# Block 0 of the attention re-planned around paired token tiles, with extra early row buffers and spread-out scatters in the expert phase

A Trainium2 kernel in Tile, reviewed for correctness before it was run.

## The reference

~~~python
import numpy as np
import jax
import jax.numpy as jnp
def _softmax(x, axis=-1):
    return jax.nn.softmax(x, axis=axis)
def _gelu(x):
    return jax.nn.gelu(x, approximate=True)
def _silu(x):
    return jax.nn.silu(x)
def _sigmoid(x):
    return jax.nn.sigmoid(x)
def _layernorm(x, axis=-1, eps=1e-05):
    m = jnp.mean(x, axis=axis, keepdims=True)
    v = jnp.var(x, axis=axis, keepdims=True)
    return (x - m) / jnp.sqrt(v + eps)
def _scatter_add(tgt, idx, src, axis=0):
    return tgt.at[idx].add(src)
def _segment_sum(src, seg, n):
    return jax.ops.segment_sum(src, seg, n)
kernel_name = 'mk_adaln_d1_jaxref_r8_efa4a6'
def setup_inputs(seed: int=0):
    np.random.seed(seed)
    _w = jnp.asarray
    def _L0_attn_setup():
        import jax, jax.numpy as jnp
        import numpy as np
        HEADS = 16
        DIM_HEAD = 128
        SCALE = 16.0
        EPS = 1e-05
        def _layernorm(x, g):
            mu = jnp.mean(x, axis=-1, keepdims=True)
            var = jnp.mean((x - mu) ** 2, axis=-1, keepdims=True)
            return (x - mu) * jax.lax.rsqrt(var + EPS) * g
        def _l2norm(t):
            return t * jax.lax.rsqrt(jnp.sum(t * t, axis=-1, keepdims=True) + 1e-12)
        key = jax.random.key(seed)
        ks = jax.random.split(key, 5)
        B, N, dim = (2, 256, 256)
        hidden = HEADS * DIM_HEAD
        x = jax.random.normal(ks[0], (B, N, dim), dtype=jnp.float32)
        g_norm = jnp.ones((dim,), dtype=jnp.float32)
        Wq = jax.random.normal(ks[1], (dim, hidden), dtype=jnp.float32) * dim ** (-0.5)
        Wkv = jax.random.normal(ks[2], (dim, 2 * DIM_HEAD), dtype=jnp.float32) * dim ** (-0.5)
        Wout = jax.random.normal(ks[3], (hidden, dim), dtype=jnp.float32) * hidden ** (-0.5)
        g_out = jnp.ones((dim,), dtype=jnp.float32)
        return {'x': x, 'g_norm': g_norm, 'Wq': Wq, 'Wkv': Wkv, 'Wout': Wout, 'g_out': g_out}
    _L0_attn_in = _L0_attn_setup()
    def _L0_ffn_setup():
        import jax, jax.numpy as jnp
        import numpy as np
        H = 256
        I = 176
        E = 8
        K = 2
        B, S = (4, 256)
        def _moe(x, router_w, w1, w2):
            b, s, h = x.shape
            xf = x.reshape(-1, h)
            T = xf.shape[0]
            logits = xf @ router_w.T
            topk_vals, topk_idx = jax.lax.top_k(logits, K)
            topk_w = jax.nn.softmax(topk_vals, axis=-1)
            exp_id = topk_idx.reshape(-1)
            exp_w = topk_w.reshape(-1)
            order = jnp.argsort(exp_id)
            x_sorted = xf[order // K]
            counts = jnp.bincount(exp_id, length=E).astype(jnp.int32)
            y1 = jax.lax.ragged_dot(x_sorted, jnp.swapaxes(w1, 1, 2), counts)
            gate, up = jnp.split(y1, 2, axis=-1)
            y_act = jax.nn.silu(gate) * up
            y2 = jax.lax.ragged_dot(y_act, jnp.swapaxes(w2, 1, 2), counts)
            inv = jnp.argsort(order)
            y_pairs = y2[inv] * exp_w[:, None]
            y = y_pairs.reshape(T, K, h).sum(axis=1)
            return y.reshape(b, s, h)
        key = jax.random.key(seed)
        k1, k2, k3, k4 = jax.random.split(key, 4)
        x = jax.random.normal(k1, (B, S, H), dtype=jnp.float32)
        router_w = jax.random.normal(k2, (E, H), dtype=jnp.float32) * 0.02
        w1 = jax.random.normal(k3, (E, 2 * I, H), dtype=jnp.float32) * 0.02
        w2 = jax.random.normal(k4, (E, H, I), dtype=jnp.float32) * 0.02
        return {'x': x, 'router_w': router_w, 'w1': w1, 'w2': w2}
    _L0_ffn_in = _L0_ffn_setup()
    _L0_c = _w((lambda *s: np.random.randn(*s).astype(np.float32) * 0.05)(2, 256))
    _L0_wmod = _w((lambda *s: np.random.randn(*s).astype(np.float32) * 0.05)(256, 6 * 256) * 256 ** (-0.5))
    _d = {'L0_attn_x': _L0_attn_in['x'], 'L0_attn_g_norm': _L0_attn_in['g_norm'], 'L0_attn_Wq': _L0_attn_in['Wq'], 'L0_attn_Wkv': _L0_attn_in['Wkv'], 'L0_attn_Wout': _L0_attn_in['Wout'], 'L0_attn_g_out': _L0_attn_in['g_out'], 'L0_ffn_router_w': _L0_ffn_in['router_w'], 'L0_ffn_w1': _L0_ffn_in['w1'], 'L0_ffn_w2': _L0_ffn_in['w2'], 'L0_c': _L0_c, 'L0_wmod': _L0_wmod}
    _x0 = _d['L0_attn_x']
    _d['L0_attn_x'] = jax.random.normal(jax.random.fold_in(jax.random.key(seed), 1), (2, 1024, 256), dtype=_x0.dtype)
    del _x0
    return _d
def reference(L0_attn_x, L0_attn_g_norm, L0_attn_Wq, L0_attn_Wkv, L0_attn_Wout, L0_attn_g_out, L0_ffn_router_w, L0_ffn_w1, L0_ffn_w2, L0_c, L0_wmod):
    def _L0_attn_ref(x, g_norm, Wq, Wkv, Wout, g_out):
        import jax, jax.numpy as jnp
        import numpy as np
        HEADS = 16
        DIM_HEAD = 128
        SCALE = 16.0
        EPS = 1e-05
        def _layernorm(x, g):
            mu = jnp.mean(x, axis=-1, keepdims=True)
            var = jnp.mean((x - mu) ** 2, axis=-1, keepdims=True)
            return (x - mu) * jax.lax.rsqrt(var + EPS) * g
        def _l2norm(t):
            return t * jax.lax.rsqrt(jnp.sum(t * t, axis=-1, keepdims=True) + 1e-12)
        B, N, dim = x.shape
        xn = _layernorm(x, g_norm)
        q = xn @ Wq
        kv = xn @ Wkv
        k, v = (kv[..., :DIM_HEAD], kv[..., DIM_HEAD:])
        q = q.reshape(B, N, HEADS, DIM_HEAD).transpose(0, 2, 1, 3)
        q = q * SCALE
        q = _l2norm(q)
        k = _l2norm(k)
        s = jnp.sqrt(SCALE).astype(x.dtype)
        q = q * s
        k = k * s
        sim = jnp.einsum('bhid,bjd->bhij', q, k)
        attn = jax.nn.softmax(sim.astype(jnp.float32), axis=-1).astype(sim.dtype)
        out = jnp.einsum('bhij,bjd->bhid', attn, v)
        out = out.transpose(0, 2, 1, 3).reshape(B, N, HEADS * DIM_HEAD)
        out = out @ Wout
        return _layernorm(out, g_out)
    def _L0_ffn_ref(x, router_w, w1, w2):
        import jax, jax.numpy as jnp
        import numpy as np
        H = 256
        I = 176
        E = 8
        K = 2
        B, S = (4, 256)
        def _moe(x, router_w, w1, w2):
            b, s, h = x.shape
            xf = x.reshape(-1, h)
            T = xf.shape[0]
            logits = xf @ router_w.T
            topk_vals, topk_idx = jax.lax.top_k(logits, K)
            topk_w = jax.nn.softmax(topk_vals, axis=-1)
            exp_id = topk_idx.reshape(-1)
            exp_w = topk_w.reshape(-1)
            order = jnp.argsort(exp_id)
            x_sorted = xf[order // K]
            counts = jnp.bincount(exp_id, length=E).astype(jnp.int32)
            y1 = jax.lax.ragged_dot(x_sorted, jnp.swapaxes(w1, 1, 2), counts)
            gate, up = jnp.split(y1, 2, axis=-1)
            y_act = jax.nn.silu(gate) * up
            y2 = jax.lax.ragged_dot(y_act, jnp.swapaxes(w2, 1, 2), counts)
            inv = jnp.argsort(order)
            y_pairs = y2[inv] * exp_w[:, None]
            y = y_pairs.reshape(T, K, h).sum(axis=1)
            return y.reshape(b, s, h)
        return _moe(x, router_w, w1, w2)
    x = L0_attn_x
    mod = (_silu(L0_c) @ L0_wmod).reshape(L0_c.shape[0], 6, 1, -1)
    sa, ca, ga, sb, cb, gb = (mod[:, 0], mod[:, 1], mod[:, 2], mod[:, 3], mod[:, 4], mod[:, 5])
    ga = (2 * (ga >= 0) - 1) * jnp.maximum(jnp.abs(ga), 0.25)
    gb = (2 * (gb >= 0) - 1) * jnp.maximum(jnp.abs(gb), 0.25)
    h = _layernorm(x, axis=-1) * (1 + ca) + sa
    x = x + ga * _L0_attn_ref(h, L0_attn_g_norm, L0_attn_Wq, L0_attn_Wkv, L0_attn_Wout, L0_attn_g_out)
    h = _layernorm(x, axis=-1) * (1 + cb) + sb
    x = x + gb * _L0_ffn_ref(h, L0_ffn_router_w, L0_ffn_w1, L0_ffn_w2)
    return x
_drawn_inputs = setup_inputs
def setup_inputs(seed=0):
    import zlib
    import numpy as np
    out = dict(_drawn_inputs(seed))
    spreads = {'L0_attn_g_norm': (1.0, 0.2), 'L0_attn_g_out': (1.0, 0.2)}
    factors = {'L0_ffn_router_w': 8.0, 'L0_ffn_w1': 8.0, 'L0_ffn_w2': 8.0}
    for name, (base, spread) in spreads.items():
        noise = np.random.default_rng([zlib.crc32(name.encode()), seed]).standard_normal(out[name].shape)
        drawn = base * np.exp(spread * noise) if base else spread * noise
        out[name] = jnp.asarray(drawn.astype(out[name].dtype))
    for name, factor in factors.items():
        out[name] = (out[name] * factor).astype(out[name].dtype)
    return out
~~~

## The kernel before

This version passed the check below.

Parts that the change does not touch are left out, as marked.

~~~python
from contextlib import ExitStack, nullcontext
import concourse.bass as bass
import concourse.tile as tile
from concourse import mybir
from concourse.bass import ts
from concourse.masks import make_identity
from concourse._compat import with_exitstack
FP = mybir.dt.float32
I32 = mybir.dt.int32
AF = mybir.ActivationFunctionType
ALU = mybir.AluOpType
AX = mybir.AxisListType
PSUM = bass.MemoryType.PSUM
P = 128
EPS = 1e-5
L2_EPS = 1e-12
HEADS = 16
SCALE = 16.0
ROOT_SCALE = 4.0
FAR = -3.0e38
@with_exitstack
def tile_adaln_attention_moe(
    ctx: ExitStack,
    tc: tile.TileContext,
    x: bass.AP,
# ... lines 26 to 36 left out
):
    nc = tc.nc
    B, N, D = x.shape
    DC = D // P
    T = B * N
    NT = T // P
    TPB = N // P
    HID = wq.shape[1]
    DH = HID // HEADS
    QB = 512
    QT = QB // P
    NBLK = T // QB
    NJ = N // P
    PAIR = 2
    E = router.shape[1]
    I2 = w1.shape[2]
    I = I2 // 2
    FC = E * I // P
    IR = I - P
    TOP = 2
    SETS = ((0, (NBLK - 1) * QT), ((NBLK - 1) * QT, NT))
    def tiles_for(n):
        return (TOP * n * P + E * (P - 1)) // P
    NM = [tiles_for(t1 - t0) for t0, t1 in SETS]
    MOST = max(t1 - t0 for t0, t1 in SETS)
    xt = x.rearrange("b (t p) d -> p (b t) d", p=P)
    ot = out.rearrange("b (t p) d -> p (b t) d", p=P)
    const = ctx.enter_context(tc.tile_pool(name="const", bufs=1))
    keep = ctx.enter_context(tc.tile_pool(name="keep", bufs=1))
    xs = keep.tile([P, NT, D], FP, name="xs")
    WEIGHT, TO, BATCH, ROW = D, D + 1, D + 2, D + 4
    rows = keep.tile([P, NT, ROW], FP, name="rows")
    hT = rows[:, :, :D].rearrange("p t (c q) -> p t c q", q=P)
    chosen = keep.tile([P, NT, TOP, E], FP, name="chosen")
    share = keep.tile([P, NT], FP, name="share")
    place = keep.tile([P, NT, TOP], FP, name="place")
    place_i = keep.tile([P, NT, TOP], I32, name="place_i")
    second_to = keep.tile([P, NT], I32, name="second_to")
    at_w1 = [keep.tile([P, n], I32, name=f"at_w1_{i}") for i, n in enumerate(NM)]
    at_w2 = [keep.tile([P, n], I32, name=f"at_w2_{i}") for i, n in enumerate(NM)]
    wkv_sb = const.tile([P, DC, 2 * DH], FP, name="wkv_sb")
    wq_sb = const.tile([P, DC, HID], FP, tag="wq", name="wq_sb")
    wout_sb = const.tile([P, HEADS, D], FP, name="wout_sb")
    rt_sb = const.tile([P, DC, E], FP, name="rt_sb")
    cT_sb = const.tile([P, DC, B], FP, name="cT_sb")
    gn_col = const.tile([P, DC], FP, name="gn_col")
    wmod_sb = keep.tile([P, DC, 6 * D], FP, tag="w1", name="wmod_sb")
# ... lines 84 to 99 left out
    ident = const.tile([P, P], FP, name="ident")
    make_identity(nc, ident)
    ones = const.tile([P, P], FP, name="ones")
    nc.vector.memset(ones, 1.0)
    before = const.tile([P, P], FP, name="before")
# ... lines 105 to 107 left out
    counts = const.tile([P, NM[0]], FP, name="counts")
    minus_half = const.tile([P, QT], FP, name="minus_half")
    nc.vector.memset(minus_half, -0.5)
    rank = const.tile([P, E], FP, name="rank")
    one_ca = const.tile([P, B, D], FP, name="one_ca")
    sa = const.tile([P, B, D], FP, name="sa")
    gg = const.tile([P, B, D], FP, name="gg")
    gb = const.tile([P, B, D], FP, name="gb")
    one_cb = const.tile([P, D], FP, name="one_cb")
    sb = const.tile([P, D], FP, name="sb")
    latest = {}
    def rsqrt(out, src, scale, add):
        nc.gpsimd.tensor_scalar(out, src, scale, add, ALU.mult, ALU.add)
        latest["pool"] = nc.gpsimd.tensor_tensor(
            out, out, minus_half[:, : out.shape[1]], ALU.pow
        ).ins
    def statistics(pool, rows, n, name):
        mv = pool.tile([P, QT, 2], FP, tag="mv", name=f"mv_{name}")[:, :n, :]
        for i, row in enumerate(rows):
            st = pool.tile([P, 6], FP, tag="st", name=f"st_{name}_{i}")
            nc.vector.bn_stats(st, row)
            nc.vector.bn_aggr(mv[:, i, :], st)
        rs = pool.tile([P, QT], FP, tag="rs", name=f"rs_{name}")[:, :n]
        rsqrt(rs, mv[:, :, 1], 1.0, EPS)
        return mv, rs
    dram = ctx.enter_context(tc.tile_pool(name="dram", bufs=1, space=bass.MemoryType.DRAM))
    sorted_x = [dram.tile([n * P, ROW], FP, name=f"sorted_x{i}") for i, n in enumerate(NM)]
    results = [
        dram.tile([(TOP * (t1 - t0) + NM[i]) * P, D], FP, name=f"results{i}")
        for i, (t0, t1) in enumerate(SETS)
    ]
    class Scattered:
        def __init__(self, name):
            self.name, self.all = name, []
        def add(self, ins):
            ins = ins.ins
            tc.declare_no_dep(ins, group=self.name, reason="each writes rows of its own")
            tc.add_to_no_dep_group(self.name, ins)
            self.all.append(ins)
        def read(self, ins):
            for s in self.all:
                tc.add_manual_dep(
# ... lines 150 to 156 left out
    EARLY = 3
    mx = ctx.enter_context(tc.tile_pool(name="mx", bufs=1))
    with ExitStack() as attn:
        big = attn.enter_context(tc.tile_pool(name="big", bufs=1))
        work = attn.enter_context(tc.tile_pool(name="work", bufs=2))
        small = attn.enter_context(tc.tile_pool(name="small", bufs=4))
        ps_s = attn.enter_context(tc.tile_pool(name="ps_s", bufs=3, space=PSUM))
        ps_o = attn.enter_context(tc.tile_pool(name="ps_o", bufs=2, space=PSUM))
        ps_m = attn.enter_context(tc.tile_pool(name="ps_m", bufs=3, space=PSUM))
        gout_bc = work.tile([P, QT, D], FP, tag="proj", name="gout_bc", bufs=1)[:, 0, :]
        nc.sync.dma_start(out=gout_bc, in_=g_out.partition_broadcast(P))
        sc = small.tile([P, DC, B], FP, tag="sc", name="sc", bufs=1)
        nc.scalar.activation(sc, cT_sb, AF.Silu)
        scb = work.tile([P, DC, B, P], FP, tag="scb", name="scb", bufs=1)
        nc.vector.tensor_copy(scb, sc.unsqueeze(3).to_broadcast([P, DC, B, P]))
        def mod_row(b, lo, n, name):
            ps = ps_m.tile([P, 2 * D], FP, tag="mm", name=f"{name}_{b}")
# ... lines 174 to 186 left out
        def gate(dst, b, lo, name):
            ps = mod_row(b, lo, D, name)
            g = work.tile([P, D], FP, tag="h", name=f"g_{name}{b}")
            nc.vector.tensor_copy(g, ps[:, :D])
            mag = work.tile([P, D], FP, tag="z", name=f"mag_{name}{b}")
# ... lines 192 to 217 left out
        def clear_sorted():
            zero = work.tile([P, ROW], FP, tag="h", name="zero")
            nc.vector.memset(zero, 0.0)
            for i, (n, to) in enumerate(zip(NM, sorted_x)):
                by_tile = to.rearrange("(m p) d -> p m d", p=P)
                nc.sync.dma_start(out=by_tile, in_=zero.unsqueeze(1).to_broadcast([P, n, ROW]))
                nobody = work.tile([P, n, 1], I32, tag="z", name=f"nobody_{i}")
# ... lines 225 to 230 left out
        def load_w1():
            w1_sb = keep.tile([P, E, DC, I2], FP, tag="w1", name="w1_sb")
# ... lines 233 to 236 left out
        def load_w2():
            w2s = const.tile([P, E, 2, D], FP, tag="wq", name="w2s")
# ... lines 239 to 243 left out
        kT = big.tile([P, T], FP, name="kT")
        vs = big.tile([P, NT, DH], FP, name="vs")
        def normalised(src, n, scale, name):
            return scaled(src, n, lengths(src, n, scale, name), name)
        def lengths(src, n, scale, name):
            sq = work.tile([P, n, DH], FP, tag="sq", name=f"sq_{name}", bufs=1)
            rn = small.tile([P, n], FP, tag="rn", name=f"rn_{name}")
# ... lines 251 to 254 left out
        def scaled(src, n, rn, name):
            vn = work.tile([P, n, DH], FP, tag=f"vn{n}", name=f"vn_{name}")
# ... lines 257 to 260 left out
        z_of, kn_of = {}, {}
        def norm_in(t, h, mv, rs, i):
            b = t // TPB
            nc.vector.scalar_tensor_tensor(
                h, xs[:, t, :], mv[:, i, 0:1], one_ca[:, b, :], ALU.subtract, ALU.mult
            )
            nc.vector.scalar_tensor_tensor(
                h, h, rs[:, i : i + 1], sa[:, b, :], ALU.mult, ALU.add
            )
        def norm_again(t, h, mv, rs, i):
            z = work.tile([P, D], FP, tag="z", name=f"z_{t}")
            nc.vector.tensor_scalar(
                z, h, mv[:, i, 0:1], rs[:, i : i + 1], ALU.subtract, ALU.mult
            )
            z_of[t] = z
        def transposed(t, both):
            z = z_of.pop(t)
            tp = ps_m.tile([P, DC, P], FP, tag="mm", name=f"tp_{t}")
            for c in range(DC):
                nc.tensor.transpose(tp[:, c, :], z[:, ts(c, P)], ident)
            for c in range(DC):
                if both and c:
                    nc.vector.tensor_scalar(
                        hT[:, t, c, :], tp[:, c, :], gn_col[:, c : c + 1], None, ALU.mult
                    )
                else:
                    nc.scalar.activation(
                        hT[:, t, c, :], tp[:, c, :], AF.Copy, scale=gn_col[:, c : c + 1]
                    )
        def key_value(t, pool, tag):
            kv = pool.tile([P, 2, DH], FP, tag=tag, name=f"kv_{t}")
            for c in range(DC):
                nc.tensor.matmul(
                    kv.rearrange("p a d -> p (a d)"),
                    hT[:, t, c, :],
                    wkv_sb[:, c, :],
                    start=(c == 0),
                    stop=(c == DC - 1),
                )
            return kv
        def value(t, kv):
            nc.scalar.copy(vs[:, t, :], kv[:, 1, :])
        def key_lengths(tiles, kvs):
            rn = small.tile([P, QT], FP, tag="rn", name=f"rnk_{tiles[0]}")[:, : len(tiles)]
            for i, kv in enumerate(kvs):
                sq = work.tile([P, HG, DH], FP, tag="sq", name=f"sqk_{tiles[i]}", bufs=1)
                nc.scalar.activation(sq[:, 0, :], kv[:, 0, :], AF.Square, accum_out=rn[:, i : i + 1])
            rsqrt(rn, rn, 1.0 / ROOT_SCALE**2, L2_EPS / ROOT_SCALE**2)
            return rn
        def normalised_keys(tiles, kvs, rn):
            for i, kv in enumerate(kvs):
                kn = work.tile([P, DH], FP, tag="vn1", name=f"vnk_{tiles[i]}")
                nc.vector.tensor_scalar(kn, kv[:, 0, :], rn[:, i : i + 1], None, ALU.mult)
                kn_of[tiles[i]] = kn
        def prep_norm(t, behind=None):
            with tc.issue_after(behind) if behind else nullcontext():
                mv, rs = statistics(small, [xs[:, t, :]], 1, f"p{t}")
                h = work.tile([P, D], FP, tag="h", name=f"h_{t}")
                norm_in(t, h, mv, rs, 0)
                mv, rs = statistics(small, [h], 1, f"n{t}")
                norm_again(t, h, mv, rs, 0)
        def prep_kv(t):
            transposed(t, False)
            kv = key_value(t, ps_m, "mm")
            value(t, kv)
            normalised_keys([t], [kv], key_lengths([t], [kv]))
        def prep_key(t):
            kp = ps_m.tile([P, P], FP, tag="mm", name=f"kp_{t}")
            nc.tensor.transpose(kp, kn_of.pop(t), ident)
            nc.scalar.copy(kT[:, ts(t, P)], kp)
        HG = QB // DH
        NG = HEADS // HG
        CW = P // HG
        class Queries:
            def __init__(self, blk):
                self.blk = blk
                self.groups = []
                self.units = [(g, i) for g in range(not blk, NG) for i in range(QT)]
                self.made = []
            def make(self, pool=ps_m, tag="mm"):
                g, i = self.units.pop(0)
                q = pool.tile([P, HG, DH], FP, tag=tag, name=f"q_{self.blk}_{i}_{g}")
                for c in range(DC):
                    nc.tensor.matmul(
                        q.rearrange("p h d -> p (h d)"),
                        hT[:, self.blk * QT + i, c, :],
                        wq_sb[:, c, ts(g, QB)],
                        start=(c == 0),
                        stop=(c == DC - 1),
                    )
                self.made.append((g, i, normalised(q, HG, SCALE, f"q{self.blk}_{i}_{g}")))
            def turn(self, only_act=False):
                g, i, qn = self.made.pop(0)
                tp = ps_m.tile([P, HG, P], FP, tag="mm", name=f"qp_{self.blk}_{i}_{g}")
                for j in range(HG):
                    nc.tensor.transpose(tp[:, j, :], qn[:, j, :], ident)
                if i == 0:
                    self.group(g)
                dst = self.groups[g][:, :, ts(i, P)]
                if i % 2 and not only_act:
                    nc.vector.tensor_copy(dst, tp)
                else:
                    nc.scalar.copy(dst, tp)
            def group(self, g):
                self.groups.append(
                    big.tile([P, HG, QB], FP, tag="qT", name=f"qT_{self.blk}_{g}", bufs=NG + 1)
                )
            def head(self, h):
                return self.groups[h // HG][:, h % HG, :]
        def attention(blk, q, steps, besides):
            b = blk * QB // N
            sums, outs, probs = {}, {}, {}
            left = {h: NJ for h in range(HEADS)}
            def score(h, j):
                s = ps_s.tile([P, QB], FP, tag="s", name=f"s_{blk}_{h}_{j}")
                nc.tensor.matmul(
                    s, kT[:, ts(b * NJ + j, P)], q.head(h), start=True, stop=True
                )
                p = work.tile([P, QB], FP, tag="p", name=f"p_{blk}_{h}_{j}", bufs=4)
                nc.scalar.activation(p, s, AF.Exp)
                probs[h, j] = p
            def gather(h, j):
                p = probs.pop((h, j))
                if j == 0:
                    outs[h] = ps_o.tile([P, QB], FP, tag="o", name=f"o_{blk}_{h}")
                    sums[h] = work.tile(
                        [P, QB], FP, tag="sum", name=f"sum_{blk}_{h}", bufs=HG + 1
                    )
                    probs[h] = p
                nc.tensor.matmul(
                    outs[h], vs[:, b * NJ + j, :], p, start=(j == 0), stop=(j == NJ - 1)
                )
                if j:
                    first = probs.pop(h) if j == 1 else sums[h]
                    latest["vector"] = nc.vector.tensor_tensor(sums[h], first, p, ALU.add).ins
                if j == NJ - 1:
                    nc.scalar.copy(q.head(h), outs.pop(h))
            def close(h0):
                den = ps_m.tile([P, QB], FP, tag="mm", name=f"den_{blk}_{h0}")
                for i in range(HG):
                    nc.tensor.matmul(
                        den[i * CW : (i + 1) * CW, :],
                        ones[:, :CW],
# ... lines 404 to 407 left out
                rden = work.tile([P, QB], FP, tag="rden", name=f"rden_{blk}_{h0}", bufs=1)
                nc.vector.reciprocal(rden, den)
                spread = dram.tile([HG, QB], FP, tag="rden", name=f"spread_{blk}_{h0}", bufs=2)
                nc.sync.dma_start(out=spread, in_=rden[::CW, :])
                for i in range(HG):
                    wide = work.tile(
                        [P, QB], FP, tag="wide", name=f"wide_{blk}_{h0 + i}", bufs=HG
                    )
                    nc.sync.dma_start(out=wide, in_=spread[i, :].partition_broadcast(P))
# ... lines 417 to 419 left out
            AHEAD = 2
            for s in steps[:AHEAD]:
                score(*s)
            for n, (h, j) in enumerate(steps):
                for f in besides.pop(n, ()):
                    f()
                if n + AHEAD < len(steps):
                    score(*steps[n + AHEAD])
                gather(h, j)
                if j == 2 and h and h % HG == 0:
                    close(h - HG)
            assert not besides
            return lambda: close(HEADS - HG)
        def project(blk, q, last):
            o = work.tile([P, QT, D], FP, tag="proj", name=f"proj_{blk}", bufs=1)
            def heads(ps, i, lo, hi):
                for h in range(lo, hi):
                    nc.tensor.matmul(
                        ps,
                        q.head(h)[:, ts(i, P)],
                        wout_sb[:, h, :],
                        start=(h == 0),
# ... lines 442 to 444 left out
            ps = [ps_m.tile([P, D], FP, tag="mm", name=f"pr_{blk}_{i}") for i in range(2)]
# ... lines 446 to 452 left out
            for i in range(2, QT):
                ps = ps_m.tile([P, D], FP, tag="mm", name=f"pr_{blk}_{i}")
# ... lines 455 to 457 left out
        class Settle:
            def __init__(self, blk, o):
                self.blk, self.o = blk, o
                self.ls = keep.tile([P, QT, E], FP, tag="ls", name=f"ls_{blk}")
                self.pools(work, small, ps_m, "mm")
            def pools(self, wide, small, psum, tag):
                self.wide, self.small, self.psum, self.tag = wide, small, psum, tag
            def of_outputs(self):
# ... lines 466 to 486 left out
            def logits(self, i):
# ... lines 488 to 495 left out
                tp = self.psum.tile([P, DC, P], FP, tag=self.tag, name=f"tp2_{t}")
                for c in range(DC):
                    nc.tensor.transpose(tp[:, c, :], row[:, ts(c, P)], ident)
                rT = self.wide.tile([P, DC, P], FP, tag="h", name=f"rT_{t}")
                nc.scalar.copy(rT, tp)
                lg = self.psum.tile([P, E], FP, tag=self.tag, name=f"lg_{t}")
# ... lines 502 to 506 left out
            def weights(self):
# ... lines 508 to 511 left out
                def largest(k):
                    m = self.small.tile([P, QT], FP, tag="m", name=f"m_{blk}_{k}")
# ... lines 514 to 519 left out
                    r = self.small.tile([P, QT], FP, tag="r", name=f"r_{blk}_{k}")
# ... lines 521 to 532 left out
        filled = [keep.tile([P, E], FP, name=f"filled_{i}") for i in range(len(SETS))]
        for f in filled:
            nc.vector.memset(f, 0.0)
        end = keep.tile([P, E], FP, name="end")
        filled_in = filled
        def count(blk, filled, work, psum, tag):
# ... lines 539 to 541 left out
            ps = psum.tile([P, 2, n, E], FP, tag=tag, name=f"count_{blk}")
# ... lines 543 to 550 left out
            own = work.tile([P, n, E], FP, tag="z", name=f"own_{blk}")
# ... lines 552 to 558 left out
        def bases(i, work):
            t0, t1 = SETS[i]
            filled = filled_in[i]
            over = work.tile([P, E, MOST], FP, tag="z", name=f"over_{i}")
# ... lines 563 to 577 left out
            base = work.tile([P, n, E], FP, tag="h", name=f"base_{i}")
# ... lines 579 to 584 left out
            first = work.tile([P, n], FP, tag="z", name=f"first_{i}")
# ... lines 586 to 593 left out
            past = work.tile([P, n, E], FP, tag="h", name=f"past_{i}")
# ... lines 595 to 600 left out
            owner = work.tile([P, n], FP, tag="z", name=f"owner_{i}")
# ... lines 602 to 604 left out
            nc.vector.tensor_scalar(at_w2[i], owner, float(2 * D), None, ALU.mult)
        def scatter(to, i, t):
            ins = nc.gpsimd.indirect_dma_start(
                out=sorted_x[i],
# ... lines 609 to 611 left out
            )
            into_x[i].add(ins)
        def scatter_some(k, t, n):
            to = work.tile([P, HG, DH], I32, tag="sq", name=f"to_{k}_{t}", bufs=1)[:, 0, :n]
            nc.vector.tensor_copy(to, place_i[:, t : t + n, k])
            for i in range(n):
                scatter(to[:, i : i + 1], 0, t + i)
        def choose_second(t0, t1):
            nc.gpsimd.tensor_copy(rows[:, t0:t1, WEIGHT], share[:, t0:t1])
            nc.gpsimd.tensor_copy(rows[:, t0:t1, TO].bitcast(I32), second_to[:, t0:t1])
        def warm(n, name):
            ps = ps_m.tile([P, QB], FP, tag="mm", name=f"warm_{name}")
            for _ in range(n):
                nc.tensor.matmul(
                    ps.rearrange("p (a b) -> p a b", b=P),
                    ones,
                    ones.unsqueeze(1).to_broadcast([P, QB // P, P]),
                    start=True,
                    stop=True,
# ... lines 631 to 633 left out
        def some_queries(tiles, h0):
            u = ps_s.tile([P, PAIR, PAIR, DH], FP, tag="s", name=f"q_{tiles[0]}_{h0}")
            for i, t in enumerate(tiles):
                for c in range(DC):
                    nc.tensor.matmul(
                        u[:, i].rearrange("p h d -> p (h d)"),
                        hT[:, t, c, :],
                        wq_sb[:, c, h0 * DH : (h0 + PAIR) * DH],
                        start=(c == 0),
                        stop=(c == DC - 1),
                    )
            return u.rearrange("p i h d -> p (i h) d")
        def turn_some(tiles, h0, vn):
            tp = ps_m.tile([P, PAIR, PAIR, P], FP, tag="mm", name=f"qp_{tiles[0]}_{h0}")
            for h in range(PAIR):
                for i in range(PAIR):
                    nc.tensor.transpose(tp[:, h, i, :], vn[:, i * PAIR + h, :], ident)
            dst = q.groups[0][:, h0 : h0 + PAIR, tiles[0] * P : (tiles[0] + PAIR) * P]
            nc.scalar.copy(dst.rearrange("p h (i k) -> p h i k", k=P), tp)
        low, high = [list(range(t, t + PAIR)) for t in range(0, QT, PAIR)]
        def first_norm(tiles, mv, rs):
            both = work.tile([P, QB], FP, tag="p", name=f"h_{tiles[0]}", bufs=4)
            hs = [both[:, ts(i, D)] for i in range(PAIR)]
            for i, t in enumerate(tiles):
                norm_in(t, hs[i], mv, rs, i)
            return hs
        def second_norm(tiles, hs, mv, rs):
            for i, t in enumerate(tiles):
                norm_again(t, hs[i], mv, rs, i)
        engines = {
            mybir.EngineType.PE,
            mybir.EngineType.DVE,
            mybir.EngineType.Activation,
            mybir.EngineType.Pool,
        }
        with tc.manual_schedule(engines=engines):
            warm(4, "a")
            x_low = statistics(small, [xs[:, t, :] for t in low], PAIR, "p_low")
            x_high = statistics(small, [xs[:, t, :] for t in high], PAIR, "p_high")
            modulate_in(0)
            none = small.tile([P, 1], FP, name="none", bufs=1)
            nc.scalar.activation(none, ones[:, 0:1], AF.Exp)
            warm(6, "b")
            h_low = first_norm(low, *x_low)
            n_low = statistics(small, h_low, PAIR, "n_low")
            h_high = first_norm(high, *x_high)
            n_high = statistics(small, h_high, PAIR, "n_high")
            second_norm(low, h_low, *n_low)
            for t in low:
                transposed(t, True)
            kv_low = [key_value(t, ps_o, "o") for t in low]
            for t, kv in zip(low, kv_low):
                value(t, kv)
            rk_low = key_lengths(low, kv_low)
            second_norm(high, h_high, *n_high)
            for t in high:
                transposed(t, True)
            q_low = some_queries(low, 0)
            normalised_keys(low, kv_low, rk_low)
            rq_low = lengths(q_low, HG, SCALE, "q_low")
            kv_high = [key_value(t, ps_o, "o") for t in high]
            q_high = some_queries(high, 0)
            for t in low:
                prep_key(t)
            turn_some(low, 0, scaled(q_low, HG, rq_low, "q_low"))
            q_more = some_queries(low, PAIR)
            rq_high = lengths(q_high, HG, SCALE, "q_high")
            for t, kv in zip(high, kv_high):
                value(t, kv)
            rk_high = key_lengths(high, kv_high)
            warm(2, "c")
            vn_high = scaled(q_high, HG, rq_high, "q_high")
            anchor = latest["multiplied"]
            turn_some(high, 0, vn_high)
            normalised_keys(high, kv_high, rk_high)
            for t in high:
                prep_key(t)
        turn_some(low, PAIR, normalised(q_more, HG, SCALE, "q_more"))
        def last_queries():
            u = some_queries(high, PAIR)
            q.rest = normalised(u, HG, SCALE, "q_rest")
        HALF = NJ // 2
        settle = None
        for blk in range(NBLK):
            steps = [(h, j) for h in range(HEADS) for j in range(NJ)]
            if blk == 0:
                steps[: 2 * NJ] = [
                    (h, j + k) for k in (0, HALF) for h in range(2) for j in range(HALF)
                ]
            besides = {n: [] for n in range(len(steps))}
            def at(h, j, f, *a):
                besides[h * NJ + j].append(lambda: f(*a))
            after = Queries(blk + 1) if blk + 1 < NBLK else None
            for h in range(HEADS):
                src = q if h < HEADS - HG else after
                if src is not None:
                    at(h, 0, src.make)
                    at(h, 4, src.turn)
            if settle is not None:
                for i in range(QT):
                    at(1 + i, 2, settle.logits, i)
                at(1 + QT, 2, settle.weights)
                at(1 + QT, 4, count, blk - 1, filled[0], work, ps_m, "mm")
            if blk == 0:
                for i, t in enumerate(range(QT, TPB)):
                    at(0, i, prep_norm, t, anchor)
                    at(0, i + 1, prep_kv, t)
                    at(0, i + 2, prep_key, t)
                at(0, 7, last_queries)
                at(1, 3, lambda: turn_some(high, PAIR, q.rest))
                for b in range(B):
                    at(2 + b, 3, gate_a, b)
                    at(2 + b, 6, gate_b, b)
# ... lines 747 to 749 left out
            if blk == 1:
                at(9, 0, clear_sorted)
            if blk == N // QB:
                at(QT + 3, 2, modulate_moe, 1)
                at(9, 0, load_w1)
            if blk == NBLK - 1:
                at(QT + 2, 2, bases, 0, work)
                times = [(k, t) for k in range(TOP) for t in range(0, SETS[0][1], 3)]
                for n, (k, t) in enumerate(times):
                    if k and not t:
                        at(QT + 3 + n, 2, choose_second, *SETS[0])
                    at(QT + 3 + n, 3, scatter_some, k, t, 3)
                at(HEADS - HG + 1, 0, load_w2)
            for t in range(TPB, NT):
                h = 8 + t - TPB
                if blk == 0:
                    at(h, 1, prep_norm, t)
                    at(h, 3, prep_kv, t)
                    at(h, 6, prep_key, t)
            last = attention(blk, q, steps, besides)
            settle = Settle(blk, project(blk, q, last))
            settle.of_outputs()
            if after is not None:
                settle.residual(0, QT)
                settle.norms()
            q = after
        w1_sb, w2s = w1_at
    with ExitStack() as moe:
        mg = moe.enter_context(tc.tile_pool(name="mg", bufs=3))
        ms = moe.enter_context(tc.tile_pool(name="ms", bufs=2))
        RING = 18
        mr = moe.enter_context(tc.tile_pool(name="mr", bufs=RING))
        my = moe.enter_context(tc.tile_pool(name="my", bufs=4))
        ps_u = moe.enter_context(tc.tile_pool(name="ps_u", bufs=3, space=PSUM))
        ps_t = moe.enter_context(tc.tile_pool(name="ps_t", bufs=3, space=PSUM))
        ps_y = moe.enter_context(tc.tile_pool(name="ps_y", bufs=2, space=PSUM))
        TURNS = 3
        acts = [mg.tile([P, 2 * P], FP, name=f"sact_{i}", bufs=1) for i in range(TURNS)]
# ... lines 788 to 790 left out
        w2_flat = w2s.rearrange("p e c d -> p (e c d)")
        last = (E - 1) * DC * I2
        PRE = 7
        def row_buffer(name):
            return mr.tile([P, TOP * D], FP, tag="x", name=name)
        class Sorted:
            def __init__(self, i, m):
                self.i, self.at = i, m
                self.m = m + sum(NM[:i])
                if self.m < EARLY:
                    self.x = mx.tile([P, ROW], FP, name=f"x_{self.m}")
                else:
                    self.x = row_buffer(f"x_{self.m}")[:, :ROW]
                load = nc.sync.dma_start(out=self.x, in_=sorted_x[i][ts(m, P), :])
                into_x[i].read(load)
            def turn(self):
                m = self.m
                tp = ps_t.tile([P, DC, P], FP, tag="t", name=f"xp_{m}")
                for c in range(DC):
                    nc.tensor.transpose(tp[:, c, :], self.x[:, ts(c, P)], ident)
                self.xT = mg.tile([P, DC, P], FP, tag="xT", name=f"xT_{m}")
                nc.scalar.copy(self.xT, tp)
            def up(self):
                m = self.m
                at = nc.values_load(
                    at_w1[self.i][0:1, self.at : self.at + 1],
                    engines=[mybir.EngineType.PE],
                    min_val=0,
                    max_val=last,
                    skip_runtime_bounds_check_because="the expert's number is clamped",
                )
                u = ps_u.tile([P, I2], FP, tag="u", name=f"su_{m}")
                for c in range(DC):
                    nc.tensor.matmul(
                        u,
                        self.xT[:, c, :],
# ... lines 827 to 830 left out
                g = mg.tile([P, I], FP, tag="g", name=f"sg_{m}")
# ... lines 832 to 834 left out
            def turn_back(self):
                m = self.m
                tp = ps_t.tile([P, 2, P], FP, tag="t", name=f"ap_{m}")
                for c in range(2):
                    nc.tensor.transpose(tp[:, c, :], self.act[:, ts(c, P)], ident)
                self.actT = mg.tile([P, 2, P], FP, tag="sactT", name=f"sactT_{m}")
                nc.scalar.copy(self.actT, tp)
            def down(self):
# ... lines 843 to 850 left out
                y = ps_y.tile([P, D], FP, tag="y", name=f"sy_{m}")
                for c in range(2):
                    nc.tensor.matmul(
                        y,
                        self.actT[:, c, :],
# ... lines 856 to 859 left out
                ysb = mg.tile([P, D], FP, tag="ysb", name=f"ysb_{m}", bufs=4)
                self.evicted = nc.vector.scalar_tensor_tensor(
                    ysb, y, self.x[:, WEIGHT : WEIGHT + 1], self.gate, ALU.mult, ALU.mult
                )
                ins = nc.gpsimd.indirect_dma_start(
                    out=results[self.i],
                    out_offset=bass.IndirectOffsetOnAxis(
                        ap=self.x[:, TO : TO + 1].bitcast(I32), axis=0
                    ),
                    in_=ysb,
                    in_offset=None,
                )
                into_results[self.i].add(ins)
            def gates(self):
                if self.i:
                    self.gate = gb[:, B - 1, :]
                    return
                self.gate = mg.tile([P, D], FP, tag="gate", name=f"gate_{self.m}")
# ... lines 878 to 881 left out
        def fetch(t):
            i = 0 if t < SETS[0][1] else 1
            at = t - SETS[i][0]
            y = row_buffer(f"y_{t}").rearrange("p (k d) -> p k d", k=TOP)
            load = nc.sync.dma_start(
                out=y,
                in_=results[i][TOP * at * P : TOP * (at + 1) * P, :].rearrange(
                    "(p k) d -> p k d", k=TOP
                ),
            )
            into_results[i].read(load)
            return y
        def combine(t, y):
            res = my.tile([P, D], FP, tag="res", name=f"res_{t}")
            nc.vector.tensor_tensor(res, y[:, 0, :], y[:, 1, :], ALU.add)
            nc.vector.tensor_tensor(res, res, xs[:, t, :], ALU.add)
            nc.sync.dma_start(out=ot[:, t, :], in_=res)
        settle.pools(mg, ms, ps_t, "t")
        gb_more = mg.tile([P, D], FP, name="gb_more", bufs=1)
        nc.vector.tensor_tensor(gb_more, gb[:, 1, :], gb[:, 0, :], ALU.subtract)
        which = [(i, m) for i, n in enumerate(NM) for m in range(n)]
        tiles = []
        fetched, have = [], 0
        LAG = 4
        for m in range(len(which) + LAG):
            while len(tiles) < min(m + 1 + PRE, len(which)):
                tiles.append(Sorted(*which[len(tiles)]))
            if m < len(tiles):
                tiles[m].turn()
            if 0 <= m - 1 < len(tiles):
                tiles[m - 1].up()
            if 0 <= m - 3 < len(tiles):
                tiles[m - 3].gates()
                tiles[m - 3].turn_back()
            if 0 <= m - LAG < len(tiles):
                tiles[m - LAG].down()
            if m < QT:
                settle.residual(m, m + 1)
# ... lines 920 to 926 left out
                count(NBLK - 1, filled[1], mg, ps_t, "t")
            elif m == 2 * QT + 3:
                bases(1, mg)
                for k in range(TOP):
                    if k:
                        choose_second(*SETS[1])
                    for t in range(*SETS[1]):
                        scatter(place_i[:, t, k : k + 1], 1, t)
            n = (m - (len(which) - 1 - PRE) + 1) * 4 // 3
            for t in range(have, min(n, SETS[0][1])):
                fetched.append((m, t, fetch(t)))
                have = t + 1
            while fetched and fetched[0][0] <= m - 2:
                with tc.issue_after(tiles[m - LAG].evicted.ins):
                    combine(*fetched.pop(0)[1:])
        assert have == SETS[0][1]
        for _, t, y in fetched:
            combine(t, y)
        fetched = [(t, fetch(t)) for t in range(*SETS[1])]
        for t, y in fetched:
            combine(t, y)
_OUT = ((2, 1024, 256), "float32")
def kernel(**inputs):
    import numpy as np
    import concourse.bacc as bacc
    from concourse.bass_utils import run_bass_kernel_spmd
    w2 = np.asarray(inputs["L0_ffn_w2"])
    laid = [
# ... lines 955 to 965 left out
    ]
    nc = bacc.Bacc("TRN2", target_bir_lowering=False, num_devices=1)
    arrays, args = {}, []
    for name, a in laid:
        a = np.ascontiguousarray(a)
        arrays[f"in_{name}_dram"] = a
        args.append(
            nc.dram_tensor(
# ... lines 974 to 977 left out
    args.append(
        nc.dram_tensor(
            "out_dram", shape, mybir.dt.from_np(np.dtype(dtype)), kind="ExternalOutput"
        ).ap()
    )
    with tile.TileContext(nc) as tc:
        tile_adaln_attention_moe(tc, *args)
    r = run_bass_kernel_spmd(nc, [arrays], core_ids=[0])
    return r.results[0]["out_dram"]
~~~

## The change

The change moves the input norms of token tiles 4 and 5 into the hand-scheduled prologue. It handles tiles 4–5 and 6–7 of batch 0 as pairs, queued behind the latest matmul on the tensor engine so that they fill gaps in block 0's score and value stream. The first query projections of block 0 are put off to make room for this. In the expert phase, five more sorted-row tiles get buffers of their own, the second set's scatters are issued one per trip, and the fetch of finished rows is re-timed.

~~~diff
--- before.py
+++ after.py
@@ -1,5 +1,5 @@
-from contextlib import ExitStack, nullcontext
+from contextlib import ExitStack
 import concourse.bass as bass
 import concourse.tile as tile
 from concourse import mybir
 from concourse.bass import ts
@@ -311,15 +311,14 @@
             for i, kv in enumerate(kvs):
                 kn = work.tile([P, DH], FP, tag="vn1", name=f"vnk_{tiles[i]}")
                 nc.vector.tensor_scalar(kn, kv[:, 0, :], rn[:, i : i + 1], None, ALU.mult)
                 kn_of[tiles[i]] = kn
-        def prep_norm(t, behind=None):
-            with tc.issue_after(behind) if behind else nullcontext():
-                mv, rs = statistics(small, [xs[:, t, :]], 1, f"p{t}")
-                h = work.tile([P, D], FP, tag="h", name=f"h_{t}")
-                norm_in(t, h, mv, rs, 0)
-                mv, rs = statistics(small, [h], 1, f"n{t}")
-                norm_again(t, h, mv, rs, 0)
+        def prep_norm(t):
+            mv, rs = statistics(small, [xs[:, t, :]], 1, f"p{t}")
+            h = work.tile([P, D], FP, tag="h", name=f"h_{t}")
+            norm_in(t, h, mv, rs, 0)
+            mv, rs = statistics(small, [h], 1, f"n{t}")
+            norm_again(t, h, mv, rs, 0)
         def prep_kv(t):
             transposed(t, False)
             kv = key_value(t, ps_m, "mm")
             value(t, kv)
@@ -372,11 +371,11 @@
             sums, outs, probs = {}, {}, {}
             left = {h: NJ for h in range(HEADS)}
             def score(h, j):
                 s = ps_s.tile([P, QB], FP, tag="s", name=f"s_{blk}_{h}_{j}")
-                nc.tensor.matmul(
+                latest["tensor"] = nc.tensor.matmul(
                     s, kT[:, ts(b * NJ + j, P)], q.head(h), start=True, stop=True
-                )
+                ).ins
                 p = work.tile([P, QB], FP, tag="p", name=f"p_{blk}_{h}_{j}", bufs=4)
                 nc.scalar.activation(p, s, AF.Exp)
                 probs[h, j] = p
             def gather(h, j):
@@ -386,11 +385,11 @@
                     sums[h] = work.tile(
                         [P, QB], FP, tag="sum", name=f"sum_{blk}_{h}", bufs=HG + 1
                     )
                     probs[h] = p
-                nc.tensor.matmul(
+                latest["tensor"] = nc.tensor.matmul(
                     outs[h], vs[:, b * NJ + j, :], p, start=(j == 0), stop=(j == NJ - 1)
-                )
+                ).ins
                 if j:
                     first = probs.pop(h) if j == 1 else sums[h]
                     latest["vector"] = nc.vector.tensor_tensor(sums[h], first, p, ALU.add).ins
                 if j == NJ - 1:
@@ -659,89 +658,130 @@
             return hs
         def second_norm(tiles, hs, mv, rs):
             for i, t in enumerate(tiles):
                 norm_again(t, hs[i], mv, rs, i)
+        middle, last = [list(range(t, t + PAIR)) for t in range(QT, TPB, PAIR)]
         engines = {
             mybir.EngineType.PE,
             mybir.EngineType.DVE,
             mybir.EngineType.Activation,
             mybir.EngineType.Pool,
         }
         with tc.manual_schedule(engines=engines):
-            warm(4, "a")
+            warm(3, "a")
             x_low = statistics(small, [xs[:, t, :] for t in low], PAIR, "p_low")
             x_high = statistics(small, [xs[:, t, :] for t in high], PAIR, "p_high")
             modulate_in(0)
             none = small.tile([P, 1], FP, name="none", bufs=1)
             nc.scalar.activation(none, ones[:, 0:1], AF.Exp)
-            warm(6, "b")
+            warm(7, "b")
             h_low = first_norm(low, *x_low)
             n_low = statistics(small, h_low, PAIR, "n_low")
             h_high = first_norm(high, *x_high)
+            second_norm(low, h_low, *n_low)
             n_high = statistics(small, h_high, PAIR, "n_high")
-            second_norm(low, h_low, *n_low)
             for t in low:
                 transposed(t, True)
             kv_low = [key_value(t, ps_o, "o") for t in low]
             for t, kv in zip(low, kv_low):
                 value(t, kv)
             rk_low = key_lengths(low, kv_low)
             second_norm(high, h_high, *n_high)
+            x_mid = statistics(small, [xs[:, t, :] for t in middle], PAIR, "p_mid")
             for t in high:
                 transposed(t, True)
             q_low = some_queries(low, 0)
             normalised_keys(low, kv_low, rk_low)
             rq_low = lengths(q_low, HG, SCALE, "q_low")
             kv_high = [key_value(t, ps_o, "o") for t in high]
-            q_high = some_queries(high, 0)
             for t in low:
                 prep_key(t)
-            turn_some(low, 0, scaled(q_low, HG, rq_low, "q_low"))
-            q_more = some_queries(low, PAIR)
-            rq_high = lengths(q_high, HG, SCALE, "q_high")
             for t, kv in zip(high, kv_high):
                 value(t, kv)
             rk_high = key_lengths(high, kv_high)
-            warm(2, "c")
+            q_high = some_queries(high, 0)
+            both = work.tile([P, QB], FP, tag="p", name="h_mid", bufs=4)
+            h_mid = [both[:, ts(i, D)] for i in range(PAIR)]
+            norm_in(middle[0], h_mid[0], *x_mid, 0)
+            vn_low = scaled(q_low, HG, rq_low, "q_low")
+            rq_high = lengths(q_high, HG, SCALE, "q_high")
+            norm_in(middle[1], h_mid[1], *x_mid, 1)
+            turn_some(low, 0, vn_low)
+            q_more = some_queries(low, PAIR)
+            n_mid = statistics(small, h_mid, PAIR, "n_mid")
+            warm(1, "c")
             vn_high = scaled(q_high, HG, rq_high, "q_high")
             anchor = latest["multiplied"]
             turn_some(high, 0, vn_high)
             normalised_keys(high, kv_high, rk_high)
             for t in high:
                 prep_key(t)
-        turn_some(low, PAIR, normalised(q_more, HG, SCALE, "q_more"))
-        def last_queries():
-            u = some_queries(high, PAIR)
-            q.rest = normalised(u, HG, SCALE, "q_rest")
-        HALF = NJ // 2
+            second_norm(middle, h_mid, *n_mid)
+        made = {}
+        def norms_of_last():
+            with tc.issue_after(anchor):
+                x_last = statistics(small, [xs[:, t, :] for t in last], PAIR, "p_last")
+                h_last = []
+                for i, t in enumerate(last):
+                    h = work.tile([P, D], FP, tag="h", name=f"h_{t}")
+                    norm_in(t, h, *x_last, i)
+                    h_last.append(h)
+                n_last = statistics(small, h_last, PAIR, "n_last")
+                second_norm(last, h_last, *n_last)
+        def on_tensor(f, *a):
+            with tc.issue_after(latest["tensor"]):
+                f(*a)
+        def turn_rows(tiles):
+            for t in tiles:
+                transposed(t, False)
+        def keys_of(tiles):
+            kvs = [key_value(t, ps_m, "mm") for t in tiles]
+            for t, kv in zip(tiles, kvs):
+                value(t, kv)
+            normalised_keys(tiles, kvs, key_lengths(tiles, kvs))
+        def turn_keys(tiles):
+            for t in tiles:
+                prep_key(t)
+        def finish_low():
+            turn_some(low, PAIR, normalised(q_more, HG, SCALE, "q_more"))
+        def make_rest():
+            made["rest"] = normalised(some_queries(high, PAIR), HG, SCALE, "q_rest")
+        def turn_rest():
+            turn_some(high, PAIR, made["rest"])
+        FIRST = ((0, NJ // 2), (NJ // 2, NJ // 2 + PAIR), (NJ // 2 + PAIR, NJ))
         settle = None
         for blk in range(NBLK):
             steps = [(h, j) for h in range(HEADS) for j in range(NJ)]
             if blk == 0:
                 steps[: 2 * NJ] = [
-                    (h, j + k) for k in (0, HALF) for h in range(2) for j in range(HALF)
+                    (h, j) for j0, j1 in FIRST for h in range(2) for j in range(j0, j1)
                 ]
             besides = {n: [] for n in range(len(steps))}
             def at(h, j, f, *a):
                 besides[h * NJ + j].append(lambda: f(*a))
             after = Queries(blk + 1) if blk + 1 < NBLK else None
             for h in range(HEADS):
                 src = q if h < HEADS - HG else after
                 if src is not None:
-                    at(h, 0, src.make)
-                    at(h, 4, src.turn)
+                    late = (12, 10, 8, 4)[h] if not blk and h < HG else 0
+                    at(h, late, src.make)
+                    at(h, late + 4, src.turn)
             if settle is not None:
                 for i in range(QT):
                     at(1 + i, 2, settle.logits, i)
                 at(1 + QT, 2, settle.weights)
                 at(1 + QT, 4, count, blk - 1, filled[0], work, ps_m, "mm")
             if blk == 0:
-                for i, t in enumerate(range(QT, TPB)):
-                    at(0, i, prep_norm, t, anchor)
-                    at(0, i + 1, prep_kv, t)
-                    at(0, i + 2, prep_key, t)
-                at(0, 7, last_queries)
-                at(1, 3, lambda: turn_some(high, PAIR, q.rest))
+                at(0, 0, norms_of_last)
+                at(0, 0, on_tensor, turn_rows, middle)
+                at(0, 1, on_tensor, keys_of, middle)
+                at(0, 3, finish_low)
+                at(0, 5, on_tensor, turn_keys, middle)
+                at(0, 5, on_tensor, turn_rows, last)
+                at(0, 6, on_tensor, keys_of, last)
+                at(1, 2, on_tensor, turn_keys, last)
+                at(1, 1, make_rest)
+                at(1, 5, turn_rest)
                 for b in range(B):
                     at(2 + b, 3, gate_a, b)
                     at(2 + b, 6, gate_b, b)
                 at(4, 4, tables)
@@ -774,8 +814,10 @@
                 settle.norms()
             q = after
         w1_sb, w2s = w1_at
     with ExitStack() as moe:
+        NEXT = 5
+        me = moe.enter_context(tc.tile_pool(name="me", bufs=1))
         mg = moe.enter_context(tc.tile_pool(name="mg", bufs=3))
         ms = moe.enter_context(tc.tile_pool(name="ms", bufs=2))
         RING = 18
         mr = moe.enter_context(tc.tile_pool(name="mr", bufs=RING))
@@ -796,10 +838,11 @@
         class Sorted:
             def __init__(self, i, m):
                 self.i, self.at = i, m
                 self.m = m + sum(NM[:i])
-                if self.m < EARLY:
-                    self.x = mx.tile([P, ROW], FP, name=f"x_{self.m}")
+                if self.m < EARLY + NEXT:
+                    pool = mx if self.m < EARLY else me
+                    self.x = pool.tile([P, ROW], FP, name=f"x_{self.m}")
                 else:
                     self.x = row_buffer(f"x_{self.m}")[:, :ROW]
                 load = nc.sync.dma_start(out=self.x, in_=sorted_x[i][ts(m, P), :])
                 into_x[i].read(load)
@@ -868,8 +911,9 @@
                     ),
                     in_=ysb,
                     in_offset=None,
                 )
+                self.scattered = ins.ins
                 into_results[self.i].add(ins)
             def gates(self):
                 if self.i:
                     self.gate = gb[:, B - 1, :]
@@ -926,14 +970,16 @@
             elif m == 2 * QT + 2:
                 count(NBLK - 1, filled[1], mg, ps_t, "t")
             elif m == 2 * QT + 3:
                 bases(1, mg)
-                for k in range(TOP):
-                    if k:
+            n = m - (2 * QT + 4)
+            if 0 <= n < TOP * QT:
+                with tc.issue_after(tiles[m - LAG].scattered):
+                    k, t = n // QT, SETS[1][0] + n % QT
+                    if k and t == SETS[1][0]:
                         choose_second(*SETS[1])
-                    for t in range(*SETS[1]):
-                        scatter(place_i[:, t, k : k + 1], 1, t)
-            n = (m - (len(which) - 1 - PRE) + 1) * 4 // 3
+                    scatter(place_i[:, t, k : k + 1], 1, t)
+            n = (m - (NM[0] + LAG)) * 3 // 2
             for t in range(have, min(n, SETS[0][1])):
                 fetched.append((m, t, fetch(t)))
                 have = t + 1
             while fetched and fetched[0][0] <= m - 2:
~~~

## The check

The check is the build for the chip, then a run in the instruction-level simulator with its race detector on. The run must end, and the outputs must be finite and agree with the reference within bounds. The ways it can end:

A. it passes
B. a data race: two accesses to the same memory (SBUF, PSUM or DRAM) that nothing orders, a PSUM bank conflict among them
C. a semaphore race: a wait that different increments can meet, or an increment or clear that is not ordered with a wait and can change what the wait sees
D. deadlock or hang: instructions wait on each other for ever, whether the build finds the cycle, the simulator stops, or the run times out
E. NaN or inf turns up in an output or on the way
F. wrong values: finite, but they differ from the reference by more than the check allows
G. a read of memory that was never written or still holds another tile's data, or an access out of bounds
H. the build refuses the kernel: no space, an operand or instruction that the hardware rules do not allow, or a check of the builder such as low-precision accumulation
I. the chip stops the program with an error

## The review, before the run

**Prologue slots (safe).**
- `ps_s` has 3 buffers, which hold `q_low`, `q_high` and `q_more`. The first two are free before the scores start. `q_more` is freed by `finish_low` at step 3, which waits on no score that needs its slot.
- `ps_o` holds `kv_low`, then `kv_high`. The DVE reads that free `kv_low` come earlier in code.
- `mv` and `rs` have 4 buffers. Their fifth and sixth tiles (`p_mid`, `n_mid`) reuse `p_low` and `p_high`, already consumed by `first_norm`.
- `p` has 4 buffers and takes three h tiles. `z_4`, `z_5` take the slots of `z_2`, `z_3`, already transposed. No cycle between engine orders appears.

**Names (safe).** `last` is rebound by `last = attention(...)`, but `norms_of_last` runs inside block 0's call, before that. The other uses pass the list as an argument.

**Keys and values of block 0 (safe).** With `FIRST`, step 8 is (0,4) and is scored at n=6; `turn_keys(middle)` runs at n=5. Step 12 is (0,6), scored at n=10; `turn_keys(last)` runs at n=10, and `besides` precedes `score`. The values are written at n=1 and n=6, before their gathers.

**Group 0 queries (safe).** Heads 2 and 3 need `turn_rest`, at n=13. Score (2,0) is emitted at n=14.

**Group 1 queries (least trust).** Block 0 makes units (1,0) to (1,3) with `late = (12, 10, 8, 4)[h]`, and turns each one at `late + 4`. `at` files work under `h * NJ + j`, so the turns land at:
- h=0: 0+16 = 16
- h=1: 8+14 = 22
- h=2: 16+12 = 28
- h=3: 24+8 = 32

The consumer is `score(*steps[n + AHEAD])` with `AHEAD = 2`. Head 4 starts at step 32, so score (4,0) is emitted at n=30 and score (4,1) at n=31. Both read `q.head(4)`, which is `groups[1][:, 0, :]`, all 512 columns. By then only i=0, 1 and 2 have been written. Columns 384–511 are written by the turn at n=32, two steps too late. In the old version that turn was at n=28.

Python does not object, because `group(1)` was created at n=16. Tile follows trace order, so the late turn becomes a write after the two reads; it does not become their producer. The accesses are ordered, so the race detector has nothing to report.

`qT` has `bufs=NG + 1` = 5 slots and `qT_0_1` is the second tile of the tag. Its slot holds no older tile, and those columns have never been written. The simulator has them as NaN.

The NaN columns of the moving operand give NaN in `s[:, 384:512]`. The Trainium skill's "ScalarE: Activation LUTs" states that Exp maps NaN to NaN. From there it enters `p`, `outs[4]`, `sums[4]`, the projection of tile 3, and the routing.

Later groups are fine: group 2's last turn is at n=60 against its first score at n=62.

**Expert phase (safe).**
- `NM` is [31, 15]. At m=0 eight tiles exist: three in `mx`, five in `me`, all with their own names. That adds about 5 KiB per partition after the attention pools close.
- Set 1 scatters run at m=12–19, after `bases(1, mg)` at m=11. The first set 1 load is made at m=24. `tiles[m - LAG].scattered` is set earlier in the same trip.
- Fetches start at m=36; the last set 0 `down` is at m=34. `have` reaches 12 at m=43, so the assertion holds. The 18-slot ring suffices.

The build should go through. The failure appears in simulation as NaN, from a read ahead of its write. The main doubt is whether it is reported as NaN or as an unwritten read.

A 4%, B 1%, C 1%, D 4%, E 48%, F 3%, G 37%, H 1%, I 1%.

Forecast: E

## The result

The version read memory that it had not written, or went out of bounds.

~~~text
RuntimeError: Attempt to read data for sbuf tensor qT_0_1_638 (id: 146) accessed memory that's partially uninitialized
~~~

## The repair

A later version passed the same check. Against the failing version:

~~~diff
--- before.py
+++ after.py
@@ -756,19 +756,19 @@
                     (h, j) for j0, j1 in FIRST for h in range(2) for j in range(j0, j1)
                 ]
             besides = {n: [] for n in range(len(steps))}
             def at(h, j, f, *a):
                 besides[h * NJ + j].append(lambda: f(*a))
             after = Queries(blk + 1) if blk + 1 < NBLK else None
             for h in range(HEADS):
                 src = q if h < HEADS - HG else after
                 if src is not None:
-                    late = (12, 10, 8, 4)[h] if not blk and h < HG else 0
+                    late = (11, 8, 5, 1)[h] if not blk and h < HG else 0
                     at(h, late, src.make)
                     at(h, late + 4, src.turn)
             if settle is not None:
                 for i in range(QT):
                     at(1 + i, 2, settle.logits, i)
                 at(1 + QT, 2, settle.weights)
                 at(1 + QT, 4, count, blk - 1, filled[0], work, ps_m, "mm")
             if blk == 0:
                 at(0, 0, norms_of_last)
~~~

## Why

The fault is the new schedule for block 0's group 1 query units:

`late = (12, 10, 8, 4)[h] if not blk and h < HG else 0`

together with `at(h, late + 4, src.turn)`.

**What each turn writes.** `Queries(0)` begins its units at group 1, because `range(not blk, NG)` is `range(1, NG)`. Its first four units are therefore (1,0) to (1,3). `turn` copies unit i into `self.groups[g][:, :, ts(i, P)]`, which is 128 of the 512 query columns for all four heads of the group. Head 4 is complete only after the fourth turn.

**When the turns happen.** N is 1024, so NJ is 8. `at` files work under `h * NJ + j`. The four turns land at these trips of the step loop:
- 0 + 16 = 16
- 8 + 14 = 22
- 16 + 12 = 28
- 24 + 8 = 32

**When the reader happens.** From trip 16 on, `steps[n]` is `(n // 8, n % 8)`, so head 4 starts at step 32. The loop runs `score(*steps[n + AHEAD])` with `AHEAD = 2`. Score (4,0) is therefore emitted at trip 30 and score (4,1) at trip 31. Both take `q.head(4)` as the moving operand, and that is all 512 columns of `groups[1][:, 0, :]`.

At trip 30 columns 0–383 are written and columns 384–511 are not. The tile exists, since `group(1)` ran at trip 16, so nothing fails in Python. Tile derives dependencies from trace order, so the turn at trip 32 becomes a write that must follow the two reads. It cannot become their producer.

`qT_0_1` is only the second tile of a tag with `bufs=NG + 1`, five slots, so it does not take over an older qT tile's slot. The tool names this tile, `qT_0_1_638`, and says `partially uninitialized`. Three written quarters out of four fit that wording.

The old version made and turned at `at(h, 0, ...)` and `at(h, 4, ...)`. Its turns fell at 4, 12, 20 and 28, and the last was two trips ahead of the reader.

**The repair.** It is one line: `late = (11, 8, 5, 1)[h] ...`. The turns now land at 15, 20, 25 and 29. The last precedes trip 30, so all four column blocks are written before score (4,0) in the trace, and Tile makes the matmul wait for them. This cures the fault; it does not hide it, since the score now reads the real queries.

Only the fourth entry was too late by this count. The turns at 16, 22 and 28 were already early enough. Moving the other three spaces the makes and turns more evenly (5, 5 and 4 trips apart, against 6, 6 and 4). A change of the last entry alone to 2 would put the turn at 30, and work in `besides` runs before the score of the same trip, so that would also put the write ahead of the read in the trace (not run).

The rest of the change (paired tiles, `issue_after`, `me` buffers, spread scatters, fetch timing) is unchanged in the passing version and is not the cause.

**What is not settled.** The message names the tensor but not the instruction or the columns. That score (4,0) is the reader follows from the order of the code: it is the first instruction in the printed code to read that group.

## On a chip

Yes, it would do harm: Tile orders the fourth turn after the two reads, so the chip would compute head 4's scores against key tiles 0 and 1, for the 128 queries of tile 3, from whatever bytes the slot held, and the output would be wrong; nothing shown here says that the chip would report it. This rests on the code's trace order; what those bytes would be on a chip is not shown.

## The review in hindsight

The review named the right tile, the right columns and the right trips, and then chose E instead of G. The deciding step was the count under "Group 1 queries": turns at 16, 22, 28 and 32 against score (4,0) emitted at n=30.

The step that went wrong is "The NaN columns of the moving operand give NaN in `s[:, 384:512]`." It assumed that the matmul would be allowed to read the unwritten columns and that the NaN would then travel through Exp to an output. The tool stopped at the read itself. The review's own finding, that "those columns have never been written", is what G describes, and that read comes before any NaN it could cause. The closing line did state this doubt and gave G 37%.

The parts marked safe were not contradicted: the passing version keeps all of them.

## What to carry to other kernels

When producers are filed by step number and the consumer runs ahead of its own step, subtract the look-ahead before comparing. Here head 4's step is 32, but its first read is emitted at 30.

Check the last partial write of a tile, not the first: a tile filled in four slices exists after one, and Python and the dependency tracker both accept an early read of it. Tile orders accesses as the code writes them, so a late write becomes one that follows the read, and the race detector need not object.

If the unwritten bytes are read directly as a matmul's moving operand, as here, expect the simulator to stop at that read, before any NaN reaches an output.
